# Gather buffers of the routed experts: one slot per tile across three scratch areas instead of a seven-slot ring, with deeper prefetch

A Trainium2 kernel in raw Bass, reviewed for correctness before it was run.

## The reference

~~~python
import numpy as np
import jax
import jax.numpy as jnp
def _softmax(x, axis=-1):
    return jax.nn.softmax(x, axis=axis)
def _gelu(x):
    return jax.nn.gelu(x, approximate=True)
def _silu(x):
    return jax.nn.silu(x)
def _sigmoid(x):
    return jax.nn.sigmoid(x)
def _layernorm(x, axis=-1, eps=1e-05):
    m = jnp.mean(x, axis=axis, keepdims=True)
    v = jnp.var(x, axis=axis, keepdims=True)
    return (x - m) / jnp.sqrt(v + eps)
def _scatter_add(tgt, idx, src, axis=0):
    return tgt.at[idx].add(src)
def _segment_sum(src, seg, n):
    return jax.ops.segment_sum(src, seg, n)
kernel_name = 'mk_macaron_d1_jaxref_r8_92c561'
def setup_inputs(seed: int=0):
    np.random.seed(seed)
    _w = jnp.asarray
    def _L0_attn_setup():
        import jax, jax.numpy as jnp
        import numpy as np
        B, L, D_INNER, N_STATE, DT_RANK = (2, 128, 256, 16, 64)
        key = jax.random.key(seed)
        k0, k1, k2, k3 = jax.random.split(key, 4)
        x = jax.random.normal(k0, (B, L, D_INNER), dtype=jnp.float32)
        W_x = jax.random.normal(k1, (DT_RANK + 2 * N_STATE, D_INNER), dtype=jnp.float32) * 0.02
        W_dt = jax.random.uniform(k2, (D_INNER, DT_RANK), minval=-0.1, maxval=0.1, dtype=jnp.float32)
        inv_dt_min = float(np.log(np.expm1(0.001)))
        inv_dt_max = float(np.log(np.expm1(0.1)))
        b_dt = jax.random.uniform(k3, (D_INNER,), minval=inv_dt_min, maxval=inv_dt_max, dtype=jnp.float32)
        A_log = jnp.log(jnp.broadcast_to(jnp.arange(1, N_STATE + 1, dtype=jnp.float32), (D_INNER, N_STATE)))
        D = jnp.ones((D_INNER,), dtype=jnp.float32)
        return {'x': x, 'W_x': W_x, 'W_dt': W_dt, 'b_dt': b_dt, 'A_log': A_log, 'D': D}
    _L0_attn_in = _L0_attn_setup()
    def _L0_ffn_setup():
        import jax, jax.numpy as jnp
        import numpy as np
        SEQ, BS, D, F, E = (128, 2, 256, 256, 8)
        key = jax.random.key(seed)
        ks = jax.random.split(key, 8)
        s = 0.02
        return {'hidden_states': jax.random.normal(ks[0], (SEQ, BS, D), jnp.float32), 'router_w': jax.random.normal(ks[1], (D, E), jnp.float32) * s, 'gate_w': jax.random.normal(ks[2], (E, D, F), jnp.float32) * s, 'up_w': jax.random.normal(ks[3], (E, D, F), jnp.float32) * s, 'down_w': jax.random.normal(ks[4], (E, F, D), jnp.float32) * s, 'shared_gate_w': jax.random.normal(ks[5], (D, F), jnp.float32) * s, 'shared_up_w': jax.random.normal(ks[6], (D, F), jnp.float32) * s, 'shared_down_w': jax.random.normal(ks[7], (F, D), jnp.float32) * s}
    _L0_ffn_in = _L0_ffn_setup()
    _d = {'L0_attn_x': _L0_attn_in['x'], 'L0_attn_W_x': _L0_attn_in['W_x'], 'L0_attn_W_dt': _L0_attn_in['W_dt'], 'L0_attn_b_dt': _L0_attn_in['b_dt'], 'L0_attn_A_log': _L0_attn_in['A_log'], 'L0_attn_D': _L0_attn_in['D'], 'L0_ffn_router_w': _L0_ffn_in['router_w'], 'L0_ffn_gate_w': _L0_ffn_in['gate_w'], 'L0_ffn_up_w': _L0_ffn_in['up_w'], 'L0_ffn_down_w': _L0_ffn_in['down_w'], 'L0_ffn_shared_gate_w': _L0_ffn_in['shared_gate_w'], 'L0_ffn_shared_up_w': _L0_ffn_in['shared_up_w'], 'L0_ffn_shared_down_w': _L0_ffn_in['shared_down_w']}
    _x0 = _d['L0_attn_x']
    _d['L0_attn_x'] = jax.random.normal(jax.random.fold_in(jax.random.key(seed), 1), (4, 512, 256), dtype=_x0.dtype)
    del _x0
    return _d
def reference(L0_attn_x, L0_attn_W_x, L0_attn_W_dt, L0_attn_b_dt, L0_attn_A_log, L0_attn_D, L0_ffn_router_w, L0_ffn_gate_w, L0_ffn_up_w, L0_ffn_down_w, L0_ffn_shared_gate_w, L0_ffn_shared_up_w, L0_ffn_shared_down_w):
    def _L0_attn_ref(x, W_x, W_dt, b_dt, A_log, D):
        import jax, jax.numpy as jnp
        import numpy as np
        B, L, D_INNER, N_STATE, DT_RANK = (2, 128, 256, 16, 64)
        R = W_dt.shape[1]
        N = A_log.shape[1]
        x_proj = x @ W_x.T
        dt_x, Bm, Cm = jnp.split(x_proj, [R, R + N], axis=-1)
        dt = jax.nn.softplus(dt_x @ W_dt.T + b_dt)
        A = -jnp.exp(A_log)
        dA = jnp.exp(jnp.einsum('bld,dn->bldn', dt, A))
        dBx = jnp.einsum('bld,bln,bld->bldn', dt, Bm, x)
        def step(h, inp):
            dA_t, dBx_t, C_t = inp
            h = dA_t * h + dBx_t
            y_t = jnp.einsum('bdn,bn->bd', h, C_t)
            return (h, y_t)
        h0 = jnp.zeros((x.shape[0], x.shape[2], N), dtype=jnp.float32)
        _, ys = jax.lax.scan(step, h0, (dA.swapaxes(0, 1), dBx.swapaxes(0, 1), Cm.swapaxes(0, 1)))
        y = ys.swapaxes(0, 1) + x * D
        return y
    def _L0_ffn_ref(hidden_states, router_w, gate_w, up_w, down_w, shared_gate_w, shared_up_w, shared_down_w):
        import jax, jax.numpy as jnp
        import numpy as np
        SEQ, BS, D, F, E = (128, 2, 256, 256, 8)
        S, B, Dm = hidden_states.shape
        x = hidden_states.reshape(-1, Dm)
        logits = x @ router_w
        expert_idx = jnp.argmax(logits, axis=-1)
        score = jax.nn.sigmoid(jnp.max(logits, axis=-1))
        xs = x * score[:, None]
        n_experts = router_w.shape[1]
        out = jnp.zeros_like(x)
        for e in range(n_experts):
            m = (expert_idx == e)[:, None]
            xe = jnp.where(m, xs, 0.0)
            h = jax.nn.silu(xe @ gate_w[e]) * (xe @ up_w[e])
            out = out + jnp.where(m, h @ down_w[e], 0.0)
        shared = jax.nn.silu(x @ shared_gate_w) * (x @ shared_up_w) @ shared_down_w
        return (out + shared).reshape(S, B, Dm)
    x = L0_attn_x
    x = x + 0.5 * _L0_ffn_ref(_layernorm(x, axis=-1), L0_ffn_router_w, L0_ffn_gate_w, L0_ffn_up_w, L0_ffn_down_w, L0_ffn_shared_gate_w, L0_ffn_shared_up_w, L0_ffn_shared_down_w)
    x = x + _L0_attn_ref(_layernorm(x, axis=-1), L0_attn_W_x, L0_attn_W_dt, L0_attn_b_dt, L0_attn_A_log, L0_attn_D)
    x = x + 0.5 * _L0_ffn_ref(_layernorm(x, axis=-1), L0_ffn_router_w, L0_ffn_gate_w, L0_ffn_up_w, L0_ffn_down_w, L0_ffn_shared_gate_w, L0_ffn_shared_up_w, L0_ffn_shared_down_w)
    return x
_drawn_inputs = setup_inputs
def setup_inputs(seed=0):
    import zlib
    import numpy as np
    out = dict(_drawn_inputs(seed))
    spreads = {'L0_attn_D': (1.0, 0.2)}
    factors = {'L0_attn_W_x': 4.722,
     'L0_attn_W_dt': 8.0,
     'L0_attn_b_dt': 7.197,
     'L0_attn_A_log': 6.79,
     'L0_ffn_router_w': 8.0,
     'L0_ffn_gate_w': 8.0,
     'L0_ffn_up_w': 8.0,
     'L0_ffn_down_w': 8.0,
     'L0_ffn_shared_gate_w': 4.54,
     'L0_ffn_shared_up_w': 4.483,
     'L0_ffn_shared_down_w': 4.482}
    for name, (base, spread) in spreads.items():
        noise = np.random.default_rng([zlib.crc32(name.encode()), seed]).standard_normal(out[name].shape)
        drawn = base * np.exp(spread * noise) if base else spread * noise
        out[name] = jnp.asarray(drawn.astype(out[name].dtype))
    for name, factor in factors.items():
        out[name] = (out[name] * factor).astype(out[name].dtype)
    return out
~~~

## The kernel before

This version passed the check below.

Parts that the change does not touch are left out, as marked.

~~~python
from contextlib import ExitStack
import concourse.bass as bass
from concourse import mybir
ALU = mybir.AluOpType
ACT = mybir.ActivationFunctionType
AX = mybir.AxisListType
F32 = mybir.dt.float32
BF16 = mybir.dt.bfloat16
I32 = mybir.dt.int32
U32 = mybir.dt.uint32
P = 128
LN_EPS = 1e-5
def macaron_kernel(nc, x, w_xT, w_dtT, b_dt, a_log, d_skip, router_w, gate_w, up_w, down_w,
                   sh_gate_w, sh_up_w, sh_down_w, out):
    BATCH, L, D = x.shape
    E, _, F = gate_w.shape
    R = w_dtT.shape[0]
    N = a_log.shape[1]
    KC = D // P
    LT = L // P
    GT = BATCH * LT
    TOK = GT * P
    RUNS = 2
    WHOLE = GT // 2 + 1
    MIXED = WHOLE
    PARTS = 4
    PROWS = P // PARTS
    NR = WHOLE + MIXED
    NQ = MIXED * PARTS
    TILE = [j // 2 + (j % 2) * WHOLE for j in range(NR)]
    WIDE = (D + 2, 2 * D + 4)
    XR = 7
    AHEAD = 3
    RING = 4
    TURNS = 3
    STATES = BATCH * N
    BY_DVE = ((2, 2, 2, 1) + (0,) * 12,) + ((1, 1, 1, 1) + (0,) * 12,) * 3
    DIAG = (4, 6, 8, 10, 12, 14)
    DIAGS = 2
    BY_PE = [s for s in range(STATES) if s % N in DIAG]
    PLAIN = [s for s in range(STATES) if s % N not in DIAG]
    DRAINS = (9,)
    PIECES = (0, 3, 6, 12)
    SHARED = E
# ... lines 45 to 47 left out
    rows = [nc.dram_tensor(f"rows{r}", [TOK, WIDE[r]], F32, kind="Internal").ap() for r in range(RUNS)]
    row_tiles = [t.rearrange("(t p) w -> p t w", p=P) for t in rows]
    half_rows = rows[1].rearrange("t (h w) -> (t h) w", h=2)
    token_out = nc.dram_tensor("token_out", [TOK, D], F32, kind="Internal").ap()
    c_dram = nc.dram_tensor("c_dram", [BATCH, N, L], F32, kind="Internal").ap()
    diag_dram = nc.dram_tensor("diag_dram", [2, len(DIAG), P, LT, P], F32, kind="Internal").ap()
    out_flat = out.rearrange("b l d -> (b l) d")
    token_out_tiles = token_out.rearrange("(t p) d -> p t d", p=P)
    with ExitStack() as ctx:
        def sb(name, shape, dt=F32):
            return ctx.enter_context(nc.sbuf_tensor(name, shape, dt))
        def sem(name):
            return ctx.enter_context(nc.semaphore(name))
# ... lines 61 to 117 left out
        tt = sb("tt", [P, 2, 4, P])
        th = sb("th", [P, 2, F])
        q_sb = sb("q_sb", [P, 2, F])
        h_sb = sb("h_sb", [P, 2, F])
        y_sb = sb("y_sb", [P, 4, D])
        da = sb("da", [P, RING, KC, L])
        hs = sb("hs", [P, RING, KC, L])
        dbx_t = sb("dbx_t", [P, TURNS, LT, D])
        gs = sb("gs", [P, 2, KC, L])
        c_sb = sb("c_sb", [P, RING, L])
        xn = xn_no[:, :, 0:D]
        sh_th = hs[:, 0]
        sh_q = hs[:, 1]
        sh_h = gs
        gu_of = [c_sb[:, 0:2], c_sb[:, 2:4]] + [dtx_t[:, u].rearrange("p (k a) d -> p k (a d)", k=KC) for u in range(2)] \
            + [dt_sb[:, u].rearrange("p (k f) -> p k f", k=KC) for u in range(2)]
        dn_of = [w_exp[:, u].rearrange("p (k d) -> p k d", k=KC) for u in range(2)] \
            + [hs[:, 2 + u // 2, u % 2].rearrange("p (k d) -> p k d", k=KC) for u in range(4)]
        xr = da[:].rearrange("p u k t -> p (u k t)")[:, 0:XR * WIDE[1]].rearrange("p (u w) -> p u w", u=XR)
        of_place = dbx_t[:, 0].rearrange("p i d -> p (i d)").bitcast(BF16).rearrange("p (i q) -> p i q", i=GT)
        here = dbx_t[:, 2].rearrange("p i d -> p (i d)")[:, 0:GT * NR].rearrange("p (i j) -> p i j", i=GT)
        ids = dbx_t[:, 1].rearrange("p i d -> p (i d)").bitcast(BF16)[:, 0:GT * 2 * NR].rearrange("p (i c j) -> p i c j", i=GT, c=2)
        log_w = tt[:].rearrange("p u a t -> p u (a t)")
        lg_sb = log_w[:, 0]
        proj = th[0:R + 2 * N].rearrange("p u f -> p (u f)")
        d_diag = q_sb[:, 0].rearrange("p (k t) -> p k t", k=KC)
        b_t = h_sb[:, 0].rearrange("p (b i n) -> p b i n", b=BATCH, i=LT)
        sg_h = y_sb[:].rearrange("p a d -> p (a d)").rearrange("p (k t) -> p k t", k=KC)
        last = dbx_t[:, 1].rearrange("p i d -> p (i d)").rearrange("p (k t) -> p k t", k=KC)
        diag = [routing, slot_m[:].rearrange("p c e i -> p c (e i)")]
        zeros = dbx_t[:, 2].rearrange("p i d -> p (i d)").rearrange("p (j x) -> p j x", j=2)
        pair = [ctx.enter_context(nc.psum_tensor(f"bank{2 * i}", [P, 2, 512], F32)) for i in range(4)]
        bank = [pair[i // 2][:, i % 2, :] for i in range(8)]
        H = bank[0:2]
        T, Y = bank[2], bank[3]
        YA = bank[6:8]
        YS = bank[4:6]
        DBX = (pair[0], pair[2])
        YR = (Y, YS[0])
        LG_T = T
        SEQ = [b[:, 0:2 * NR].rearrange("p (c j) -> p c j", c=2) for b in (YA[0], T)]
        B_T = Y[:, 0:BATCH * LT * N].rearrange("p (b i n) -> p b i n", b=BATCH, i=LT)
        LG = Y.rearrange("p (i b e) -> p b i e", i=LT, b=BATCH)[:, :, :, 0:E]
        RANKS = Y[:, 0:E * GT]
        COUNTS = Y[:, E * GT:2 * E * GT]
# ... lines 163 to 168 left out
        consts = sem("consts")
        pool_chain = sem("pool_chain")
        dve_chain = sem("dve_chain")
        ln_stats, ln_rstd, ln_xn, ln_tp, ln_xnT = (sem(f"ln_{s}") for s in ("stats", "rstd", "xn", "tp", "xnT"))
        rt_lg, rt_lgc, rt_logits, rt_top, rt_exp, rt_onehot, rt_count, rt_read, rt_expert, rt_score, rt_place, rt_seq, rt_ids = (
            sem(f"rt_{s}") for s in ("lg", "lgc", "logits", "top", "exp", "onehot", "count", "read", "expert", "score", "place",
                                     "seq", "ids"))
        half_gu, half_tanh, half_mul, half_hidden = (sem(f"half_{s}") for s in ("gu", "tanh", "mul", "hidden"))
        sh_gu, sh_tanh, sh_mul, sh_hidden, sh_y, sh_x = (
            sem(f"sh_{s}") for s in ("gu", "tanh", "mul", "hidden", "y", "x"))
        ff_gu, ff_tanh, ff_mul, ff_hidden, ff_tp, ff_tpc, ff_y, ff_yc = (
            sem(f"ff_{s}") for s in ("gu", "tanh", "mul", "hidden", "tp", "tpc", "y", "yc"))
        ff_in = [sem(f"ff_in{u}") for u in range(XR)]
        rest_in = [sem(f"rest_in{u}") for u in range(XR)]
        ff_out = [sem(f"ff_out{u}") for u in range(4)]
        ln_shift = sem("ln_shift")
        wc_gu, wc_dn = sem("wc_gu"), sem("wc_dn")
        xn_out = sem("xn_out")
        rest_out = sem("rest_out")
        table_set = sem("table_set")
        xr_set = sem("xr_set")
        da_zero = sem("da_zero")
        back_in = [sem(f"back_in{b}") for b in range(BATCH)]
        back_x = sem("back_x")
        a_ready = sem("a_ready")
        pj_all, pj_copy, pj_bt, pj_btc, pj_z, pj_abs, pj_max, pj_exp, pj_w, pj_rest, pj_ln, pj_sum, pj_dt, pj_tp, pj_dtx = (
# ... lines 195 to 197 left out
        zero_set, diag_zero = sem("zero_set"), sem("diag_zero")
        diag_b = [sem(f"diag_b{j}") for j in range(len(DIAG))]
        diag_in = [sem(f"diag_in{u}") for u in range(DIAGS)]
        c_in = [sem(f"c_in{u}") for u in range(RING)]
# ... lines 202 to 210 left out
        def hidden_rows(r, b):
            return sg_h if (r, b) in ((0, 3), (1, 0)) else sh_h[:, b % 2]
        def shared_out(r, q):
            return YA[q % 2] if r == 1 or q // 2 in (1, 3) else YS[q % 2]
        def states_by(engine, s):
            return sum({"dve": BY_DVE[t // N][t % N] > 0, "act": BY_DVE[t // N][t % N] < LT}[engine] for t in PLAIN if t < s)
        def plain_buffer(s):
            return dbx_t[:, PLAIN.index(s) % TURNS]
        def turned_before(s):
            return PLAIN[PLAIN.index(s) - TURNS] + 1 if PLAIN.index(s) >= TURNS else 0
        def piece(p):
            fo, h = divmod(p, 2)
            return fo, slice(h * L // 2, (h + 1) * L // 2), (2 * BATCH if h else 0) + fo + 1, h
        def last_one(s):
            return s == STATES - 1
        def seq(b):
            return slice((b % 2) * L, (b % 2 + 1) * L)
        block = ctx.enter_context(nc.Block())
        def uses(u):
            return len(range(u, NR, 4))
        def xr_uses(u):
            return len(range(u, NR, XR))
        def part_expert(i, g):
            return expert[0:1, WHOLE + PARTS * i + g:WHOLE + PARTS * i + g + 1]
        def gu_part(i, g):
            return gu_of[3 * (i % 2) + g - 1]
        def dn_part(i, g):
            return dn_of[3 * (i % 2) + g - 1]
        @block.sync
        def _(sp):
            def rows_of(b):
                return slice(b * LT, (b + 1) * LT)
            for b in range(BATCH):
                sp.dma_start(x_sb[:, rows_of(b), :], x_rows[:, rows_of(b), :]).then_inc(x_in[b], 16)
# ... lines 245 to 249 left out
            for k in range(KC):
                for w, lo in ((gate_w, 0), (up_w, F)):
                    sp.dma_start(w_gu[:, k, 0:E, lo:lo + F],
                                 w[:, k * P:(k + 1) * P, :].rearrange("e p f -> p e f")).then_inc(experts_in, 16)
            sp.dma_start(w_x[:], w_xT.rearrange("(k p) r -> p k r", p=P)).then_inc(small_in, 16)
# ... lines 255 to 258 left out
            def xn_rows(r):
                sp.wait_ge(rt_score, r + 1)
                for b in range(BATCH):
                    sp.dma_start(row_tiles[r][:, rows_of(b), 0:D + 2], xn_no[:, rows_of(b), :]).then_inc(xn_out, 16)
            def rest_rows(b):
                sp.wait_ge(sh_x, GT // 2 + LT // 2 * (b + 1))
# ... lines 265 to 274 left out
            def diag_clear(u):
                for j in range(0, len(DIAG), 2):
                    sp.wait_ge(ff_yc, 6 + 5 * u + j)
                    sp.dma_start(diag_dram[u, j:j + 2].rearrange("j p i q -> p j (i q)"), zeros).then_inc(diag_zero, 16)
            def diag_write(b, j):
                sp.wait_ge(pj_btc, b + 1)
                if j == 0 and b < 2:
                    sp.wait_ge(diag_zero, 16 * len(DIAG))
                if j == 0 and b >= 2:
                    last_load(len(DIAG) * (b - 1) - 1)
# ... lines 285 to 300 left out
            sp.wait_ge(ff_out[0], 16 * 2)
            sp.dma_start(row_tiles[1][:, :, D + 2:], xn_no[:]).then_inc(table_set, 16)
            sp.wait_ge(table_set, 16)
            sp.wait_ge(zero_set, 1)
# ... lines 305 to 311 left out
            AT = [max(t - 1, 4) for t in BY_PE]
# ... lines 313 to 329 left out
        def _(pool):
# ... lines 331 to 343 left out
            nc.gpsimd.memset(whole_upto[:], 0.0)
            nc.gpsimd.memset(parts_upto[:], 0.0)
            nc.gpsimd.iota(tile_no[:], [[1, NQ]], base=0, channel_multiplier=0, allow_small_or_imprecise_dtypes=True)
            nc.gpsimd.iota(tile_last[:], [[P, GT]], base=P, channel_multiplier=0, allow_small_or_imprecise_dtypes=True)
            nc.gpsimd.iota(tile_one[:], [[1, GT]], base=1, channel_multiplier=0, allow_small_or_imprecise_dtypes=True)
            nc.gpsimd.iota(col_no[:], [[1, P]], base=0, channel_multiplier=0, allow_small_or_imprecise_dtypes=True)
            link(nc.gpsimd.iota(part_no[:], [[0, 1]], base=0, channel_multiplier=1, allow_small_or_imprecise_dtypes=True))
            nc.gpsimd.affine_select(out=ident[:], in_=ident[:], compare_op=ALU.not_equal, fill=1.0, base=0,
                                    pattern=[[-1, P]], channel_multiplier=1)
            nc.gpsimd.affine_select(out=before[:], in_=before[:], compare_op=ALU.is_gt, fill=0.0, base=0,
                                    pattern=[[1, P]], channel_multiplier=-1)
            nc.gpsimd.memset(keep[:, :, 0:1], 0.0).then_inc(consts, 1)
            nc.gpsimd.memset(xr, 0.0).then_inc(xr_set, 1)
            def rstd_of(c, b):
                tiles = slice(b * LT, (b + 1) * LT)
                pool.wait_ge(ln_stats, BATCH * c + b + 1)
                link(nc.gpsimd.tensor_scalar(var_eps[:, tiles], mv[:, tiles, 1], 1.0, LN_EPS, ALU.mult, ALU.add))
                nc.gpsimd.tensor_tensor(rstd[:, tiles], var_eps[:, tiles], neg_half[:], ALU.pow).then_inc(ln_rstd, 1)
            def shift(b):
                tiles = slice(b * LT, (b + 1) * LT)
                pool.wait_ge(ln_rstd, BATCH * 2 + b + 1)
                link(nc.gpsimd.tensor_tensor(mean_rstd[:], mv[:, tiles, 0], rstd[:, tiles], ALU.mult))
                nc.gpsimd.tensor_scalar(mean_rstd[:], mean_rstd[:], -1.0, None, ALU.mult).then_inc(ln_shift, 1)
            def normalise(c, b, tiles=range(LT)):
                pool.wait_ge(ln_rstd, BATCH * c + b + 1)
                if (c, b) == (1, 1):
                    pool.wait_ge(ln_xn, GT + LT)
                for i in (LT * b + t for t in tiles):
                    nc.gpsimd.tensor_scalar(xn[:, i], x_sb[:, i, :], mv[:, i, 0:1], rstd[:, i:i + 1],
                                            ALU.subtract, ALU.mult).then_inc(ln_xn, 1)
            def experts(r):
                rows_back = (token_out, out_flat)[r]
                def gather(j, lo, hi, source, done, row):
                    u = j % XR
                    nc.gpsimd.indirect_dma_start(
                        out=xr[:, u, lo:hi], out_offset=None, in_=source,
                        in_offset=bass.IndirectOffsetOnAxis(ap=row, axis=0),
                        bounds_check=source.shape[0] - 1, oob_is_err=False).then_inc(done[u], 16)
                pool.wait_ge(rt_ids, r + 1)
                pool.wait_ge(xn_out, 16 * BATCH * (r + 1))
                if r == 0:
                    pool.wait_ge(xr_set, 1)
                else:
                    pool.wait_ge(sc_h, STATES)
                for j in range(XR):
                    gather(j, 0, WIDE[0], (rows[0], half_rows)[r], ff_in, (row_token, row_half[:, 0])[r][:, TILE[j]:TILE[j] + 1])
                if r == 1:
                    pool.wait_ge(rest_out, 16 * BATCH)
                    for j in range(XR):
                        gather(j, WIDE[0], WIDE[1], half_rows, rest_in, row_half[:, 1, TILE[j]:TILE[j] + 1])
                if r == 0:
                    nc.gpsimd.memset(zeros, 0.0).then_inc(zero_set, 1)
                for j in range(NR):
                    pool.wait_ge(ff_yc, NR * r + j + 1)
                    nc.gpsimd.indirect_dma_start(
                        out=rows_back, out_offset=bass.IndirectOffsetOnAxis(ap=row_token[:, TILE[j]:TILE[j] + 1], axis=0),
                        in_=y_sb[:, j % 4, :], in_offset=None, bounds_check=TOK - 1, oob_is_err=False).then_inc(ff_out[j % 4], 16)
                    if j + XR < NR:
                        gather(j + XR, 0, WIDE[r], rows[r], ff_in, row_token[:, TILE[j + XR]:TILE[j + XR] + 1])
                    if r == 1 and j in DRAINS:
                        nc.gpsimd.drain()
                if r == 0:
                    nc.gpsimd.drain()
            def combine(b):
                pool.wait_ge(sh_x, LT // 2 * (b + 1))
                pool.wait_ge(back_in[b], 16)
                tiles = slice(LT * b, LT * (b + 1))
                nc.gpsimd.tensor_tensor(x_sb[:, tiles], xn[:, tiles], x_sb[:, tiles], ALU.add).then_inc(back_x, 1)
            def scan(b):
                for n in range(N):
                    s = N * b + n
# ... lines 415 to 436 left out
            experts(0)
            nc.gpsimd.memset(da[:, :, :, 0:1], 0.0).then_inc(da_zero, 1)
            pool.wait_ge(small_in, 16 * 4)
            pool.wait_ge(consts, 1)
            for k in range(KC):
                nc.gpsimd.tensor_scalar(d_diag[:, k, :], ident[:], d_sb[:, k:k + 1], None, ALU.mult).then_inc(consts, 1)
            for b in range(BATCH - 1):
                rstd_of(1, b)
# ... lines 445 to 451 left out
        def _(act):
# ... lines 453 to 460 left out
            def shared_tanh(r, b, fo):
                u = 2 * BATCH * r + 2 * b + fo
                act.wait_ge(sh_gu, u + 1)
                if u >= 2:
                    act.wait_ge(sh_mul, u - 1)
                nc.scalar.activation(sh_th[:, u % 2], shared_banks(r, b, fo)[0], ACT.Tanh, scale=0.5).then_inc(sh_tanh, 1)
            def tanh_piece(p):
                fo, part, n, h = piece(p)
                if p == 0:
                    act.wait_ge(c_rows, 16 * BATCH)
                    act.wait_ge(pj_bt, BATCH)
                act.wait_ge((half_gu, sh_gu)[h], n)
                nc.scalar.activation(th[:, 0], T[:, 0:L // 2], ACT.Tanh, scale=0.5).then_inc((half_tanh, sh_tanh)[h], 1)
            def routed(r):
                def tanh(j):
                    act.wait_ge(ff_gu, NR * r + j + 1)
                    if r > 0 or j >= 2:
                        act.wait_ge(ff_mul, NR * r + j - 1)
                    nc.scalar.activation(th[:, j % 2], H[j % 2][:, 0:F], ACT.Tanh, scale=xr[:, j % XR, D:D + 1]).then_inc(ff_tanh, 1)
                def copy(j, lo=0, hi=4):
                    act.wait_ge(ff_tp, (NR + 2) * r + j + 2)
                    nc.scalar.activation(tt[:, (j + 1) % 2, lo:hi], T[:, lo * P:hi * P].rearrange("p (a t) -> p a t", t=P),
                                         ACT.Copy).then_inc(ff_tpc, 1)
                def part_dn(i, g):
                    e = act.value_load(part_expert(i, g), min_val=0, max_val=E - 1)
                    if i >= 2:
                        act.wait_ge(ff_y, NR * r + 2 * i - 2)
                    nc.scalar.activation(dn_part(i, g), w_dn[:, :, bass.ds(e, 1), :].squeeze(2), ACT.Copy).then_inc(wc_dn, 1)
                act.wait_ge(rt_expert, r + 1)
                if r == 0:
                    act.wait_ge(experts_in, 16 * 3 * KC)
                copy(-1, lo=2)
                for j in range(NR):
                    tanh(j)
                    copy(j, lo=2 if j == 0 else 0, hi=2 if j == NR - 1 else 4)
                    for g in ((1, 2) if j % 2 == 0 else (3,)):
                        part_dn(j // 2, g)
                copy(NR, hi=2)
            def route_copy(r):
                act.wait_ge(rt_lg, r + 1)
                nc.scalar.activation(lg_sb, LG_T, ACT.Copy).then_inc(rt_lgc, 1)
            def route(r):
                act.wait_ge(rt_top, r + 1)
                nc.scalar.activation(score[:, 0], top[:], ACT.Exp, scale=-1.0).then_inc(rt_exp, 1)
            def project_copy(b):
                act.wait_ge(pj_all, b + 1)
# ... lines 507 to 516 left out
            def project_exp(b):
                act.wait_ge(pj_abs, KC * (b + 1))
                nc.scalar.activation(w_exp[:], w_exp[:], ACT.Exp, scale=-1.0).then_inc(pj_exp, 1)
            def project_ln(b):
                act.wait_ge(pj_exp, b + 1)
# ... lines 522 to 524 left out
            def decay(s):
                if s >= RING:
                    act.wait_ge(sc_h, s - RING + 1)
                for k in range(KC):
                    nc.scalar.activation(da[:, s % RING, k, 1:L], dt_sb[:, k, seq(s // N)][:, 1:L], ACT.Exp,
                                         scale=a_neg[:, k, s % N:s % N + 1]).then_inc(sc_da, 1)
            def outer(s):
                b, n = divmod(s, N)
# ... lines 533 to 535 left out
                if s == 0:
                    act.wait_ge(diag_zero, 16 * len(DIAG))
                if turned_before(s):
                    act.wait_ge(sc_dbx, turned_before(s))
# ... lines 540 to 544 left out
            def normalise(b, i):
# ... lines 546 to 548 left out
                nc.scalar.activation(xn[:, t], x_sb[:, t, :], ACT.Identity, bias=mean_rstd[:, i:i + 1],
                                     scale=rstd[:, t:t + 1]).then_inc(ln_xn, 1)
            def ahead(s):
                if s % N == 0:
# ... lines 553 to 599 left out
            act.wait_ge(a_ready, 1)
            nc.scalar.activation(a_neg[:], a_exp[:], ACT.Copy, scale=-1.0).then_inc(a_ready, 1)
            for fo in range(KC):
                shared_tanh(0, 2, fo)
# ... lines 604 to 631 left out
        def _(pe):
# ... lines 633 to 635 left out
            def ln_transposes(c, q):
                pe.wait_ge(ln_xn, GT * c + 2 * q + 2)
                if c == 2:
                    if q == 4:
                        pe.wait_ge(half_hidden, KC)
                    pe.wait_ge(ln_xnT, (GT // 2) * c + min(q, GT // 2 - 2))
                    if q == GT // 2 - 1:
                        pe.wait_ge(sc_dve, states_by("dve", STATES))
                    pe.wait_ge(pj_dtx, 2 * min(q // 2 + 3, BATCH))
                elif c == 1:
                    if q == 0:
# ... lines 647 to 654 left out
                for i in range(2):
                    for k in range(KC):
                        last = nc.tensor.transpose(dst[:, (i * KC + k) * P:(i * KC + k + 1) * P],
                                                   xn[:, 2 * q + i, k * P:(k + 1) * P], ident[:])
                last.then_inc(ln_tp, 1)
            def ln_batch(c, b):
                for q in range(2 * b, 2 * b + 2):
                    ln_transposes(c, q)
            def route(r):
                pe.wait_ge(ln_xnT, (GT // 2) * (2 * r + 1))
                for k in range(KC):
                    for b in range(BATCH):
                        last = nc.tensor.matmul(LG_T[32 * b:32 * (b + 1), :], w_rt[:, k, :], xnT[:, k, b * L:(b + 1) * L],
                                                start=(k == 0), stop=(k == KC - 1))
                last.then_inc(rt_lg, 1)
            def route_turn(r):
                pe.wait_ge(rt_lgc, r + 1)
                for i in range(LT):
                    last = nc.tensor.transpose(Y[:, i * P:(i + 1) * P], lg_sb[:, i * P:(i + 1) * P], ident[:])
                last.then_inc(rt_logits, 1)
            def count(r):
                pe.wait_ge(rt_onehot, r + 1)
                flat = onehot[:].rearrange("p e i -> p (e i)")
                nc.tensor.matmul(RANKS, before[:], flat, start=True, stop=True)
                nc.tensor.matmul(COUNTS, ones[:], flat, start=True, stop=True).then_inc(rt_count, 1)
            def sequence(r):
                for i in range(GT):
                    if i % (GT // 2) == 0:
                        pe.wait_ge(rt_place, 2 * r + 1 + i // (GT // 2))
                    last = nc.tensor.matmul(SEQ[r].rearrange("p c j -> p (c j)"), of_place[:, i, :], ids[:, i].rearrange("p c j -> p (c j)"),
                                            start=(i == 0), stop=(i == GT - 1))
                last.then_inc(rt_seq, 1)
            def shared_down(r, b, halves=(0, 1)):
                pe.wait_ge(sh_hidden, 2 * (BATCH * r + b + 1))
                if (r, b) == (0, 1):
                    pe.wait_ge(rt_ids, 1)
                if (r, b) == (0, 2):
                    pe.wait_ge(ff_yc, NR)
                if (r, b) == (0, 3):
                    pe.wait_ge(pj_dtx, 2)
                elif (r, b) == (1, 0):
                    pe.wait_ge(sc_x, KC * BATCH)
                for q in (2 * b + h for h in halves):
                    if q >= 2 and (r, b) not in ((0, 1), (0, 3)):
                        pe.wait_ge(sh_x, (GT // 2) * r + q - 1)
                    for i in range(2):
                        for k in range(KC):
                            t = (2 * q + i) % LT
                            last = nc.tensor.matmul(shared_out(r, q)[:, i * D:(i + 1) * D], hidden_rows(r, b)[:, k, t * P:(t + 1) * P],
                                                    w_dn[:, k, SHARED, :], start=(k == 0), stop=(k == KC - 1))
                    last.then_inc(sh_y, 1)
            def shared_gate_up(r, b, fo, halves=(0, 1)):
                if (r, b, fo) == (0, 1, 1):
# ... lines 708 to 716 left out
                elif (r, b, fo) == (0, 2, 1):
                    pe.wait_ge(ff_yc, NR)
                pe.wait_ge(ln_xnT, (GT // 2) * 2 * r + 2 * b + 2)
                for h in halves:
# ... lines 721 to 723 left out
                if 1 in halves:
                    last.then_inc(sh_gu, 1)
            def shared_piece(p):
                fo, part, n, h = piece(p)
# ... lines 728 to 731 left out
                if p > 0:
                    pe.wait_ge((sh_hidden, half_hidden)[h], 2 * BATCH + 1 if h == 0 else n - 2 * BATCH)
                for half in range(2):
                    for k in range(KC):
                        last = nc.tensor.matmul(T[:, half * L // 2:(half + 1) * L // 2],
                                                w_gu[:, k, SHARED, half * F + fo * P:half * F + (fo + 1) * P], xnT[:, k, part],
                                                start=(k == 0), stop=(k == KC - 1))
                last.then_inc((half_gu, sh_gu)[h], 1)
            def routed(r):
                def gate_up(j):
# ... lines 742 to 748 left out
                    for k in range(KC):
                        w = w_gu[:, k, bass.ds(e, 1), :].squeeze(1)
                        if mixed:
                            for g in range(PARTS):
                                part = slice(g * PROWS, (g + 1) * PROWS)
                                last = nc.tensor.matmul(H[j % 2][part, :], tt[:, j % 2, 2 + k, part], gu_part(i, g)[:, k, :] if g else w,
                                                        start=(k == 0), stop=(k == KC - 1))
                        else:
                            last = nc.tensor.matmul(H[j % 2][:, :], tt[:, j % 2, 2 + k], w, start=(k == 0), stop=(k == KC - 1))
                    last.then_inc(ff_gu, 1)
                def turn(j):
                    if j >= 0:
                        pe.wait_ge(ff_tpc, (NR + 2) * r + j + 1)
                    if j >= 1:
                        pe.wait_ge(ff_hidden, NR * r + j)
                        for k in range(KC):
                            last = nc.tensor.transpose(T[:, k * P:(k + 1) * P], h_sb[:, (j - 1) % 2, k * P:(k + 1) * P], ident[:])
                    if j + 1 < NR:
                        u = (j + 1) % XR
                        pe.wait_ge(ff_in[u], 16 * (xr_uses(u) * r + (j + 1) // XR + 1))
                        for k in range(KC):
                            last = nc.tensor.transpose(T[:, (2 + k) * P:(3 + k) * P], xr[:, u, k * P:(k + 1) * P], ident[:])
                    last.then_inc(ff_tp, 1)
                def down(j):
                    i, mixed = divmod(j, 2)
                    e = pe.value_load(part_expert(i, 0) if mixed else expert[0:1, i:i + 1], min_val=0, max_val=E - 1)
                    pe.wait_ge(ff_tpc, (NR + 2) * r + j + 3)
                    if mixed:
                        pe.wait_ge(wc_dn, 3 * (MIXED * r + i + 1))
                    if j >= 2:
                        pe.wait_ge(ff_yc, NR * r + j - 1)
                    elif j == 1:
                        pe.wait_ge(sh_x, (4, GT)[r])
                    for k in range(KC):
                        w = w_dn[:, k, bass.ds(e, 1), :].squeeze(1)
                        if mixed:
                            for g in range(PARTS):
                                part = slice(g * PROWS, (g + 1) * PROWS)
                                last = nc.tensor.matmul(YR[j % 2][part, 0:D], tt[:, j % 2, k, part], dn_part(i, g)[:, k, :] if g else w,
                                                        start=(k == 0), stop=(k == KC - 1))
                        else:
                            last = nc.tensor.matmul(YR[j % 2][:, 0:D], tt[:, j % 2, k], w, start=(k == 0), stop=(k == KC - 1))
                    last.then_inc(ff_y, 1)
                if r == 0:
                    pe.wait_ge(experts_in, 16 * 3 * KC)
# ... lines 794 to 826 left out
            def project_z(b, k):
# ... lines 828 to 830 left out
                if (b, k) == (2, 0):
                    pe.wait_ge(ln_xnT, GT)
                nc.tensor.matmul(pj_bank(b, k), w_dt[:, k * P:(k + 1) * P], proj[0:R], start=True, stop=True).then_inc(pj_z, 1)
            def turn_dt(b, h):
                pe.wait_ge(pj_dt, KC * (b + 1))
# ... lines 836 to 984 left out
        def _(dve):
# ... lines 986 to 990 left out
            def stats_of(c, b):
# ... lines 992 to 994 left out
                for i in range(LT * b, LT * (b + 1)):
                    last = nc.vector.bn_aggr(mv[:, i], stats[:, i])
                last.then_inc(ln_stats, 1)
            def normalise(c, b):
                dve.wait_ge(ln_stats, BATCH * c + b + 1)
# ... lines 1000 to 1019 left out
            def route(r):
# ... lines 1021 to 1038 left out
                RANK, COUNT = (t.rearrange("p (e i) -> p e i", e=E) for t in (RANKS, COUNTS))
# ... lines 1040 to 1081 left out
            def tile_experts(r):
# ... lines 1083 to 1086 left out
                link(nc.vector.tensor_reduce(expert_f[:], past, AX.X, ALU.add))
                nc.vector.tensor_scalar(expert[:], expert_f[:], float(E - 1), None, ALU.min).then_inc(rt_expert, 1)
            def row_ids(r):
                dve.wait_ge(rt_seq, r + 1)
# ... lines 1091 to 1093 left out
                if r == 0:
                    nc.vector.tensor_tensor(row_token[:], row_f[:, 1], row_f[:, 0], ALU.add).then_inc(rt_ids, 1)
                else:
                    link(nc.vector.tensor_tensor(row_f[:, 1], row_f[:, 1], row_f[:, 0], ALU.add))
                    for h in range(2):
                        nc.vector.tensor_scalar(row_half[:, h], row_f[:, 1], 2.0, float(h), ALU.mult, ALU.add)
                    nc.vector.tensor_copy(row_token[:], row_f[:, 1]).then_inc(rt_ids, 1)
            def shared_result(r, b, halves=(0, 1)):
                for q in (2 * b + h for h in halves):
                    dve.wait_ge(sh_y, (GT // 2) * r + q + 1)
                    rows = x_sb[:, 2 * q:2 * q + 2]
                    nc.vector.scalar_tensor_tensor(out=rows, in0=shared_out(r, q).rearrange("p (i d) -> p i d", i=2), scalar=0.25,
                                                   in1=rows, op0=ALU.mult, op1=ALU.add).then_inc(sh_x, 1)
            def part_gu(r, i, g):
                if i >= MIXED:
# ... lines 1109 to 1119 left out
            def routed(r):
                def hidden(j):
                    u = j % 2
                    dve.wait_ge(ff_tanh, NR * r + j + 1)
                    nc.vector.scalar_tensor_tensor(out=q_sb[:, u], in0=th[:, u], scalar=1.0, in1=H[u][:, 0:F],
                                                   op0=ALU.add, op1=ALU.mult).then_inc(ff_mul, 1)
                    dve.wait_ge(ff_mul, NR * r + j + 1)
                    if j >= 2:
                        dve.wait_ge(ff_tp, (NR + 2) * r + j + 1)
                    nc.vector.tensor_tensor(h_sb[:, u], q_sb[:, u], H[u][:, F:], ALU.mult).then_inc(ff_hidden, 1)
                def result(j):
                    u = j % 4
                    dve.wait_ge(ff_y, NR * r + j + 1)
                    if r > 0 or j >= 4:
                        dve.wait_ge(ff_out[u], 16 * (uses(u) * r + j // 4))
                    if r == 1 and j < XR:
                        dve.wait_ge(rest_in[j], 16)
                    if r == 0:
                        nc.vector.tensor_scalar(y_sb[:, u], YR[j % 2][:, 0:D], xr[:, j % XR, D + 1:D + 2], None,
                                                ALU.mult).then_inc(ff_yc, 1)
                    else:
                        nc.vector.scalar_tensor_tensor(out=y_sb[:, u], in0=YR[j % 2][:, 0:D], scalar=xr[:, j % XR, D + 1:D + 2],
                                                       in1=xr[:, j % XR, D + 2:2 * D + 2], op0=ALU.mult, op1=ALU.add).then_inc(ff_yc, 1)
                for j in range(NR):
                    hidden(j)
                    if j >= 2:
                        result(j - 2)
                    for g in ((1, 2) if j % 2 == 0 else (3,)):
                        part_gu(r, j // 2 + 1, g)
                result(NR - 2)
                result(NR - 1)
            def combine(b):
                dve.wait_ge(sh_x, LT // 2 * (b + 1))
                dve.wait_ge(back_in[b], 16)
                tiles = slice(LT * b, LT * (b + 1))
# ... lines 1155 to 1178 left out
            def outer(s):
# ... lines 1180 to 1183 left out
                if s == 0:
                    dve.wait_ge(diag_zero, 16 * len(DIAG))
                if turned_before(s):
                    dve.wait_ge(sc_dbx, turned_before(s))
# ... lines 1188 to 1234 left out
            def add_y(b):
                dve.wait_ge(sc_tp, N * (b + 1))
                for k in range(KC):
                    rows = x_sb[:, b * LT:(b + 1) * LT, k * P:(k + 1) * P]
                    nc.vector.tensor_tensor(rows, rows, YA[k].rearrange("p (i d) -> p i d", i=LT), ALU.add).then_inc(sc_x, 1)
            for b in range(BATCH):
                dve.wait_ge(x_in[b], 16)
# ... lines 1242 to 1301 left out
_NAMES = ['x', 'W_x', 'W_dt', 'b_dt', 'A_log', 'D', 'router_w', 'gate_w', 'up_w', 'down_w',
          'shared_gate_w', 'shared_up_w', 'shared_down_w']
def kernel(**inputs):
# ... lines 1305 to 1309 left out
    for name in _NAMES:
# ... lines 1311 to 1318 left out
        args.append(nc.dram_tensor("in_" + name, a.shape, mybir.dt.from_np(a.dtype), kind="ExternalInput").ap())
    shape = np.asarray(inputs["L0_attn_x"]).shape
    out = nc.dram_tensor("out", shape, F32, kind="ExternalOutput").ap()
# ... lines 1322 to 1325 left out
~~~

## The change

The seven-slot ring that received gathered token rows is replaced by a private place for each of the 18 tiles. `tile_rows(r, j)` puts the places in parts of `da`, of `xn_no` (second run only) and of `dbx_t` that are idle during the routed phase. With no slot used twice, gathers can run further ahead: 11 tiles up front in the first run and 9 in the second, then two more after each finished tile. Each tile gets its own `ff_in` semaphore, and the split half-row gathers of the second run stay limited to the first `HALVED` = 7 tiles.

~~~diff
--- before.py
+++ after.py
@@ -28,9 +28,12 @@
     NR = WHOLE + MIXED
     NQ = MIXED * PARTS
     TILE = [j // 2 + (j % 2) * WHOLE for j in range(NR)]
     WIDE = (D + 2, 2 * D + 4)
-    XR = 7
+    IN_DA = (15, 7)
+    IN_XN = (0, 8)
+    HALVED = 7
+    FIRST = (11, 9)
     AHEAD = 3
     RING = 4
     TURNS = 3
     STATES = BATCH * N
@@ -132,9 +135,11 @@
         gu_of = [c_sb[:, 0:2], c_sb[:, 2:4]] + [dtx_t[:, u].rearrange("p (k a) d -> p k (a d)", k=KC) for u in range(2)] \
             + [dt_sb[:, u].rearrange("p (k f) -> p k f", k=KC) for u in range(2)]
         dn_of = [w_exp[:, u].rearrange("p (k d) -> p k d", k=KC) for u in range(2)] \
             + [hs[:, 2 + u // 2, u % 2].rearrange("p (k d) -> p k d", k=KC) for u in range(4)]
-        xr = da[:].rearrange("p u k t -> p (u k t)")[:, 0:XR * WIDE[1]].rearrange("p (u w) -> p u w", u=XR)
+        da_flat = da[:].rearrange("p u k t -> p (u k t)")
+        xn_flat = xn_no[:].rearrange("p i d -> p (i d)")
+        dbx_flat = dbx_t[:].rearrange("p u i d -> p (u i d)")
         of_place = dbx_t[:, 0].rearrange("p i d -> p (i d)").bitcast(BF16).rearrange("p (i q) -> p i q", i=GT)
         here = dbx_t[:, 2].rearrange("p i d -> p (i d)")[:, 0:GT * NR].rearrange("p (i j) -> p i j", i=GT)
         ids = dbx_t[:, 1].rearrange("p i d -> p (i d)").bitcast(BF16)[:, 0:GT * 2 * NR].rearrange("p (i c j) -> p i c j", i=GT, c=2)
         log_w = tt[:].rearrange("p u a t -> p u (a t)")
@@ -177,10 +182,10 @@
         sh_gu, sh_tanh, sh_mul, sh_hidden, sh_y, sh_x = (
             sem(f"sh_{s}") for s in ("gu", "tanh", "mul", "hidden", "y", "x"))
         ff_gu, ff_tanh, ff_mul, ff_hidden, ff_tp, ff_tpc, ff_y, ff_yc = (
             sem(f"ff_{s}") for s in ("gu", "tanh", "mul", "hidden", "tp", "tpc", "y", "yc"))
-        ff_in = [sem(f"ff_in{u}") for u in range(XR)]
-        rest_in = [sem(f"rest_in{u}") for u in range(XR)]
+        ff_in = [sem(f"ff_in{j}") for j in range(NR)]
+        rest_in = [sem(f"rest_in{j}") for j in range(HALVED)]
         ff_out = [sem(f"ff_out{u}") for u in range(4)]
         ln_shift = sem("ln_shift")
         wc_gu, wc_dn = sem("wc_gu"), sem("wc_dn")
         xn_out = sem("xn_out")
@@ -227,10 +232,12 @@
             return slice((b % 2) * L, (b % 2 + 1) * L)
         block = ctx.enter_context(nc.Block())
         def uses(u):
             return len(range(u, NR, 4))
-        def xr_uses(u):
-            return len(range(u, NR, XR))
+        def tile_rows(r, j):
+            home, at = (da_flat, j) if j < IN_DA[r] else (xn_flat, j - IN_DA[r]) if j < IN_DA[r] + IN_XN[r] \
+                else (dbx_flat, j - IN_DA[r] - IN_XN[r])
+            return home[:, at * WIDE[r]:(at + 1) * WIDE[r]]
         def part_expert(i, g):
             return expert[0:1, WHOLE + PARTS * i + g:WHOLE + PARTS * i + g + 1]
         def gu_part(i, g):
             return gu_of[3 * (i % 2) + g - 1]
@@ -352,9 +359,9 @@
                                     pattern=[[-1, P]], channel_multiplier=1)
             nc.gpsimd.affine_select(out=before[:], in_=before[:], compare_op=ALU.is_gt, fill=0.0, base=0,
                                     pattern=[[1, P]], channel_multiplier=-1)
             nc.gpsimd.memset(keep[:, :, 0:1], 0.0).then_inc(consts, 1)
-            nc.gpsimd.memset(xr, 0.0).then_inc(xr_set, 1)
+            nc.gpsimd.memset(da_flat[:, 0:IN_DA[0] * WIDE[0]], 0.0).then_inc(xr_set, 1)
             def rstd_of(c, b):
                 tiles = slice(b * LT, (b + 1) * LT)
                 pool.wait_ge(ln_stats, BATCH * c + b + 1)
                 link(nc.gpsimd.tensor_scalar(var_eps[:, tiles], mv[:, tiles, 1], 1.0, LN_EPS, ALU.mult, ALU.add))
@@ -373,34 +380,35 @@
                                             ALU.subtract, ALU.mult).then_inc(ln_xn, 1)
             def experts(r):
                 rows_back = (token_out, out_flat)[r]
                 def gather(j, lo, hi, source, done, row):
-                    u = j % XR
                     nc.gpsimd.indirect_dma_start(
-                        out=xr[:, u, lo:hi], out_offset=None, in_=source,
+                        out=tile_rows(r, j)[:, lo:hi], out_offset=None, in_=source,
                         in_offset=bass.IndirectOffsetOnAxis(ap=row, axis=0),
-                        bounds_check=source.shape[0] - 1, oob_is_err=False).then_inc(done[u], 16)
+                        bounds_check=source.shape[0] - 1, oob_is_err=False).then_inc(done[j], 16)
                 pool.wait_ge(rt_ids, r + 1)
                 pool.wait_ge(xn_out, 16 * BATCH * (r + 1))
                 if r == 0:
                     pool.wait_ge(xr_set, 1)
                 else:
                     pool.wait_ge(sc_h, STATES)
-                for j in range(XR):
-                    gather(j, 0, WIDE[0], (rows[0], half_rows)[r], ff_in, (row_token, row_half[:, 0])[r][:, TILE[j]:TILE[j] + 1])
                 if r == 1:
+                    for j in range(HALVED):
+                        gather(j, 0, WIDE[0], half_rows, ff_in, row_half[:, 0, TILE[j]:TILE[j] + 1])
                     pool.wait_ge(rest_out, 16 * BATCH)
-                    for j in range(XR):
+                    for j in range(HALVED):
                         gather(j, WIDE[0], WIDE[1], half_rows, rest_in, row_half[:, 1, TILE[j]:TILE[j] + 1])
+                for j in range(r * HALVED, FIRST[r]):
+                    gather(j, 0, WIDE[r], rows[r], ff_in, row_token[:, TILE[j]:TILE[j] + 1])
                 if r == 0:
                     nc.gpsimd.memset(zeros, 0.0).then_inc(zero_set, 1)
                 for j in range(NR):
                     pool.wait_ge(ff_yc, NR * r + j + 1)
                     nc.gpsimd.indirect_dma_start(
                         out=rows_back, out_offset=bass.IndirectOffsetOnAxis(ap=row_token[:, TILE[j]:TILE[j] + 1], axis=0),
                         in_=y_sb[:, j % 4, :], in_offset=None, bounds_check=TOK - 1, oob_is_err=False).then_inc(ff_out[j % 4], 16)
-                    if j + XR < NR:
-                        gather(j + XR, 0, WIDE[r], rows[r], ff_in, row_token[:, TILE[j + XR]:TILE[j + XR] + 1])
+                    for t in range(FIRST[r] + 2 * j, min(FIRST[r] + 2 * j + 2, NR)):
+                        gather(t, 0, WIDE[r], rows[r], ff_in, row_token[:, TILE[t]:TILE[t] + 1])
                     if r == 1 and j in DRAINS:
                         nc.gpsimd.drain()
                 if r == 0:
                     nc.gpsimd.drain()
@@ -475,9 +483,9 @@
                 def tanh(j):
                     act.wait_ge(ff_gu, NR * r + j + 1)
                     if r > 0 or j >= 2:
                         act.wait_ge(ff_mul, NR * r + j - 1)
-                    nc.scalar.activation(th[:, j % 2], H[j % 2][:, 0:F], ACT.Tanh, scale=xr[:, j % XR, D:D + 1]).then_inc(ff_tanh, 1)
+                    nc.scalar.activation(th[:, j % 2], H[j % 2][:, 0:F], ACT.Tanh, scale=tile_rows(r, j)[:, D:D + 1]).then_inc(ff_tanh, 1)
                 def copy(j, lo=0, hi=4):
                     act.wait_ge(ff_tp, (NR + 2) * r + j + 2)
                     nc.scalar.activation(tt[:, (j + 1) % 2, lo:hi], T[:, lo * P:hi * P].rearrange("p (a t) -> p a t", t=P),
                                          ACT.Copy).then_inc(ff_tpc, 1)
@@ -763,12 +771,11 @@
                         pe.wait_ge(ff_hidden, NR * r + j)
                         for k in range(KC):
                             last = nc.tensor.transpose(T[:, k * P:(k + 1) * P], h_sb[:, (j - 1) % 2, k * P:(k + 1) * P], ident[:])
                     if j + 1 < NR:
-                        u = (j + 1) % XR
-                        pe.wait_ge(ff_in[u], 16 * (xr_uses(u) * r + (j + 1) // XR + 1))
+                        pe.wait_ge(ff_in[j + 1], 16 * (r + 1))
                         for k in range(KC):
-                            last = nc.tensor.transpose(T[:, (2 + k) * P:(3 + k) * P], xr[:, u, k * P:(k + 1) * P], ident[:])
+                            last = nc.tensor.transpose(T[:, (2 + k) * P:(3 + k) * P], tile_rows(r, j + 1)[:, k * P:(k + 1) * P], ident[:])
                     last.then_inc(ff_tp, 1)
                 def down(j):
                     i, mixed = divmod(j, 2)
                     e = pe.value_load(part_expert(i, 0) if mixed else expert[0:1, i:i + 1], min_val=0, max_val=E - 1)
@@ -1131,16 +1138,16 @@
                     u = j % 4
                     dve.wait_ge(ff_y, NR * r + j + 1)
                     if r > 0 or j >= 4:
                         dve.wait_ge(ff_out[u], 16 * (uses(u) * r + j // 4))
-                    if r == 1 and j < XR:
+                    if r == 1 and j < HALVED:
                         dve.wait_ge(rest_in[j], 16)
                     if r == 0:
-                        nc.vector.tensor_scalar(y_sb[:, u], YR[j % 2][:, 0:D], xr[:, j % XR, D + 1:D + 2], None,
+                        nc.vector.tensor_scalar(y_sb[:, u], YR[j % 2][:, 0:D], tile_rows(r, j)[:, D + 1:D + 2], None,
                                                 ALU.mult).then_inc(ff_yc, 1)
                     else:
-                        nc.vector.scalar_tensor_tensor(out=y_sb[:, u], in0=YR[j % 2][:, 0:D], scalar=xr[:, j % XR, D + 1:D + 2],
-                                                       in1=xr[:, j % XR, D + 2:2 * D + 2], op0=ALU.mult, op1=ALU.add).then_inc(ff_yc, 1)
+                        nc.vector.scalar_tensor_tensor(out=y_sb[:, u], in0=YR[j % 2][:, 0:D], scalar=tile_rows(r, j)[:, D + 1:D + 2],
+                                                       in1=tile_rows(r, j)[:, D + 2:2 * D + 2], op0=ALU.mult, op1=ALU.add).then_inc(ff_yc, 1)
                 for j in range(NR):
                     hidden(j)
                     if j >= 2:
                         result(j - 2)
~~~

## The check

The check is the build for the chip, then a run in the instruction-level simulator with its race detector on. The run must end, and the outputs must be finite and agree with the reference within bounds. The ways it can end:

A. it passes
B. a data race: two accesses to the same memory (SBUF, PSUM or DRAM) that nothing orders, a PSUM bank conflict among them
C. a semaphore race: a wait that different increments can meet, or an increment or clear that is not ordered with a wait and can change what the wait sees
D. deadlock or hang: instructions wait on each other for ever, whether the build finds the cycle, the simulator stops, or the run times out
E. NaN or inf turns up in an output or on the way
F. wrong values: finite, but they differ from the reference by more than the check allows
G. a read of memory that was never written or still holds another tile's data, or an access out of bounds
H. the build refuses the kernel: no space, an operand or instruction that the hardware rules do not allow, or a check of the builder such as low-precision accumulation
I. the chip stops the program with an error

## The review, before the run

Sizes: GT = 16, NR = 18, WIDE = (258, 516), STATES = 64.

**Extents.**
- Run 0, `da`: 15·258 = 3870 of 4096 floats.
- Run 0, `dbx_flat`: 3·258 = 774 floats, inside `dbx_t[:, 0]`. `zeros` starts at 2048, so there is no overlap.
- Run 1, `da`: 7·516 = 3612, as before.
- Run 1, `xn_flat`: 8·516 = 4128 = 16·258, an exact fit.
- Run 1, `dbx_flat`: 1548, reaching into `dbx_t[:, 1]`.

**Coverage and counts.**
- Run 0 gathers 0..10 up front. It then issues 11,12 / 13,14 / 15,16 / 17 after tiles 0..3.
- Run 1 gathers 0..6 as halves, then 7 and 8 whole. It then issues 9..17 in pairs after tiles 0..4.
- Each `ff_in[j]` gets 16 per run, and PE waits `16 * (r + 1)`, so 16 then 32. Run 1 cannot add its share before run 0's wait is met.
- `rest_in[j]` gets 16 once, and its wait is guarded by `j < HALVED`. Whole-row gathers start only after `pool.wait_ge(rest_out, 16 * BATCH)`.
- No new cycle: no gather waits for a tile later than the one that releases it.

**`dbx_t`, run 0 (tiles 15–17).**
- The previous contents are `of_place`, which PE reads in `sequence`. PE raises `rt_seq`, DVE waits for it and raises `rt_ids`, and Pool waits `rt_ids` before any gather.
- The next writer is `outer(0)` on DVE and ACT. The visible `diag_zero` wait proves only `ff_yc` ≥ 15, which is not enough alone.
- The inputs of `outer(0)` come from the projection of the combined rows. Those need `back_in`, hence every run-0 scatter, hence `ff_yc` = 18. That count covers the PE transposes, the ACT scale reads and the DVE reads of tile 17. Part of this chain lies in omitted lines, but the data dependence requires it.

**`dbx_t`, run 1.**
- `of_place` and `ids` are released by the second `rt_ids`.
- `last`, in `dbx_t[:, 1]`, is presumably consumed by PE for the final scan state. `add_y` waits `sc_tp`, and normalisation and routing of the last batch follow it, so it precedes `rt_ids`.

**`xn_no`, run 1.**
- The PE transposes finish before the logits.
- The DMA reads in `xn_rows(1)` are closed by `xn_out` ≥ 128.
- Nothing visible reads `xn` afterwards: the shared path uses `xnT`, and `combine` belongs to run 0.

**`da`.**
- Run 0 is preceded by the widened memset and `xr_set`. The later zeroing of column 0 follows Pool's wait for `ff_yc` = 18.
- Run 1 keeps `sc_h` ≥ STATES.
- The newly used tail, 3612..3870, has no other visible user in run 0.

**Rows skipped by `oob_is_err=False`.**
- `da` is zeroed for run 0.
- The three `dbx_t` tiles are not zeroed, but `of_place` was fully written because PE read it all. Pairs of bf16 zeros and ones read as fp32 are finite.
- Run 1 leftovers are decays, normalised rows, one-hots, ids and scan products, all finite. Ids span 288 floats; the rest of tile 17's place was written during the scan.
- Each token is its own output row, and the skipped rows are not scattered.

**Pool DMA load.** Gathers and scatters in run 0 total 36, as before. Run 1 issues 35 before the drain at j = 9 (34 before the change) and 8 after it. The run-0 stretch of 36 already passed, so a count limit is unlikely to bite. Initial depth rises from 7 to 11 and from 14 to 16.

**Build.** The shown uses of `XR`, `xr` and `xr_uses` are all replaced. Semaphores grow by 11, against the 256 on the core, of which some are reserved. The tuple and conditional in `tile_rows` parse as intended, and the slices are contiguous and 4-byte aligned. The arithmetic is unchanged.

**Least trust:** the three tiles in `dbx_t`, whose release to `outer(0)` rests on a long chain rather than on a wait at the spot.

Chances: A 86%, B 5%, C 1%, D 1%, E 1%, F 1%, G 2%, H 2%, I 1%.

Forecast: A.

## The result

The version passed the check. It also gave the right result on a Trainium2 chip.

## Why

The change holds because it removes slot reuse inside a run, and every area it borrows is idle while the tiles sit in it. With the shapes given, GT = 16, NR = 18, `WIDE` = (258, 516).

**Semaphores.** `.then_inc(done[j], 16)` adds 16 to `ff_in[j]` once per run, and PE waits `pe.wait_ge(ff_in[j + 1], 16 * (r + 1))`, so 16 and then 32. Keeping seven semaphores with the deeper prefetch would have put two gathers on one count at once. The Trainium skill's DMA page warns that such a count can be met before the earlier transfer has fully landed. That variant was not run.

**Issue order.** In run 0 tile t ≥ 11 is now issued after tile (t − 11) // 2, where the ring issued it after tile t − 7. In run 1, for t ≥ 9, it is after tile (t − 9) // 2. Neither is ever later than before, and the shown waits gain no new event, so the change adds no circular wait among the semaphores.

**Half rows and whole rows.** In run 1 tiles 7 and 8 are gathered whole in the loop that starts at `r * HALVED`. That loop stands after `pool.wait_ge(rest_out, 16 * BATCH)`, so the second half of each source row is there. Had the loop stood above that wait, it could have read `rows[1]` while it was being written (not run).

**Fit.** Run 0 uses 15·258 = 3870 of 4096 floats in `da` and 774 in `dbx_t[:, 0]`, clear of `zeros` at 2048. Run 1 uses 3612 in `da`, 8·516 = 4128 in `xn_no`, and 1548 in `dbx_t`.

**Bytes that a skipped row leaves.** The 18 tiles have 2304 places for 2048 tokens, so at least 256 places are empty. The old memset ended at 7·516 = 3612, exactly where tile 14 of run 0 begins. The new memset runs to `IN_DA[0] * WIDE[0]` = 3870. With the old extent, an empty place in tile 14, had it one, could have been read unwritten (not run). `down` gives an even tile one expert, and eight experts sharing 2048 tokens fill at least nine tiles of 128, which is `WHOLE`, so tile 14 may have none; the lines that fill the tiles are left out. In run 0 tiles 15 to 17 lie on `of_place`, which PE reads in full before `rt_seq`, so it was written.

**`xn_no`.** `IN_XN = (0, 8)` keeps it out of run 0, where the copy that increments `table_set` reads `xn_no[:]`. In run 1, `pool.wait_ge(xn_out, 16 * BATCH * (r + 1))`, 128, closes the row stores. The transposes of `xn` precede the routing result that `rt_ids` reports.

**`dbx_t`.** Before the gathers, `rt_ids` follows `rt_seq`, which follows PE's last read of `of_place` and `ids`. After them, in run 0, `outer(0)` writes the area again. Its wait on `diag_zero` stands behind `sp.wait_ge(ff_yc, 6 + 5 * u + j)`, at most 15, so it does not cover tiles 15 to 17. The order has to come from elsewhere; the data dependence points to the longer chain through the scatters, `back_in`, `combine` and the projection.

In run 1, tile 17 ends at float 524 of `dbx_t[:, 1]`, past the 288 floats of `ids`. It also overlaps `last`: all but the first 8 floats of its first half, and the first 12 floats of its second half.

**What the evidence does not settle.** The links of the `back_in` chain and the reader of `last` stand in lines left out. The race detector found nothing there, but no run shows which wait carries the order.

## On a chip

A simulator pass may leave open whether the Pool queue's descriptor space holds the larger burst of gathers: the Trainium skill's page on debugging hangs lists too many descriptors for the 16 KiB per-partition carveout as a cause of hangs. The right result on a Trainium2 chip answers that for this kernel and these inputs; nothing shown says whether the simulator models that space.

## The review in hindsight

The forecast was right. Two steps decided it. One was the count per semaphore: "PE waits `16 * (r + 1)`, so 16 then 32". The other was the walk through each borrowed area in each run, asking who used it last and who uses it next.

The review also picked the right place to distrust. It saw that `diag_zero` "proves only `ff_yc` ≥ 15", worked out that this misses tiles 15 to 17, and then found that the inputs of `outer(0)` need every run-0 scatter.

Two steps could have been tighter. The absence of a new cycle rests on a loosely worded line, "no gather waits for a tile later than the one that releases it". Comparing the release tile of each gather with the ring's, (t − 11) // 2 or (t − 9) // 2 against t − 7, and seeing that no wait on a new event was added, is a firmer argument. The review also noted the "widened memset" without saying that the old extent ends exactly where tile 14 of run 0 starts, so that the widening is what covers that tile.

## What to carry to other kernels

When a ring of slots becomes one slot per item in borrowed scratch memory, check for each borrowed area both the last use before and the first use after, separately in each run of the code. Check that any initialising memset grew with the new extent, and that transfers now in flight together do not share a semaphore count, unless the wait takes their total. For deadlock, compare the new issue point of each transfer with the old one, look for added waits, and count the transfers now in flight against the queue's descriptor space. A nearby wait that covers most items is not proof for the last few, so count how far it reaches.
